# A change to a kernel

A Trainium2 kernel in Tile for eight cores. Each change is traced through the code before it is run; then its result is given, and at the end why.

## The inputs

From the reference program:

~~~python
kernel_name = 'mk_xattn_ffn_d2_seqx_r4_84fccd'
~~~

The reference program's inputs, by name, type and shape, before any split over the cores:

~~~text
x: bfloat16 [16, 128, 512]
ctx_512: bfloat16 [16, 128, 128]
L0_xattn_Wq: bfloat16 [512, 512]
L0_xattn_Wkv_expand: bfloat16 [1024, 128]
L0_xattn_Wout: bfloat16 [512, 512]
L0_ffn_Wg: bfloat16 [8, 512]
L0_ffn_W1: bfloat16 [8, 256, 512]
L0_ffn_W2: bfloat16 [8, 512, 256]
L0_ffn_W3: bfloat16 [8, 256, 512]
L0_ffn_bias: bfloat16 [8]
L1_ffn_gate_w: bfloat16 [2816, 512]
L1_ffn_down_w: bfloat16 [512, 1408]
L1_ffn_gate_norm_w: bfloat16 [512]
L1_ffn_down_norm_w: bfloat16 [1408]
~~~

## The kernel

This version passes the check below.

~~~python
from concourse import mybir
import concourse.bass as bass
from concourse.masks import make_identity
DT = mybir.dt
AF = mybir.ActivationFunctionType
ALU = mybir.AluOpType
AX = mybir.AxisListType
BF = DT.bfloat16
F32 = DT.float32
ALL = ("core_a", "core_b", "hbm")
GROUPS = [list(range(8))]
EPS = 1e-5
NEG = -1.0e30
MAGIC = 12582912.0
def input_shard_spec():
    return {
        "x": (ALL, None, None),
        "ctx_512": (ALL, None, None),
        "L1_ffn_gate_w": (ALL, None),
        "L1_ffn_down_w": (ALL, None),
    }
class Task:
    def __init__(self, gen, prio, ready):
        self.gen, self.prio, self.ready = gen, prio, ready
        self.done = None
        self.req = self.got = None
        self.eng, self.end = None, 0
class Order:
    LAT = 200
    LAT_SAME = 130
    TICK = 3413
    HANDICAP = {"dve": 700}
    T_WARM = 3000
    def __init__(self, banks):
        self.free = {}
        self.banks = {i: 0 for i in range(banks)}
        self.tasks = []
        self.cur = None
        self.cols = {}
        self.warm = None
    def spawn(self, gen, prio):
        t = Task(gen, prio, self.cur.ready + self.LAT if self.cur else 0)
        self.tasks.append(t)
        prev, self.cur = self.cur, t
        self._next(t)
        self.cur = prev
        return t
    def rel(self, *banks):
        for i in banks:
            self.banks[i] = self.cur.ready + self.LAT
    def _next(self, t):
        try:
            got, t.got = t.got, None
            t.req = t.gen.send(got)
        except StopIteration:
            t.done = t.ready + self.LAT
            self.tasks.remove(t)
    def start(self, t):
        k, v = t.req[:2]
        if k == "join":
            return max(t.ready, v.done) if v.done is not None else None
        if k == "until":
            return max(t.ready, v)
        lat = 0 if t.eng is None else self.LAT_SAME if k == t.eng else self.LAT
        st = max(t.ready, t.end + lat, self.free.get(k, 0))
        if len(t.req) > 2:
            n = t.req[2]
            return max(st, sorted(self.banks.values())[n - 1]) if len(self.banks) >= n else None
        return st
    def pick(self, *options):
        return min(options, key=lambda o: max(self.cur.ready + self.LAT, self.free.get(o[0], 0)) + o[1] + self.HANDICAP.get(o[0], 0))
    def pe_time(self, st, cols):
        i = int(st // self.TICK)
        self.cols[i] = self.cols.get(i, 0) + cols
        return cols * (0.53 if self.cols.get(i - 1, 0) > 3060 else 0.84)
    def keep_warm(self, st):
        t = max(self.free.get("pe", 0), self.T_WARM)
        while t + 500 < st:
            t += self.pe_time(t, 512)
            self.warm()
    def run(self):
        while self.tasks:
            best = None
            for t in self.tasks:
                st = self.start(t)
                if st is None:
                    continue
                key = (st + 60 * t.prio, t.prio)
                if best is None or key < best[0]:
                    best = (key, st, t)
            assert best is not None, "no chain can go on"
            _, st, t = best
            k, v = t.req[:2]
            if len(t.req) > 2:
                t.got = sorted(self.banks, key=self.banks.get)[:t.req[2]]
                for i in t.got:
                    del self.banks[i]
            if k in ("join", "until"):
                t.ready = st
            else:
                if k == "pe":
                    if self.warm:
                        self.keep_warm(st)
                    v = self.pe_time(st, v)
                self.free[k] = st + v
                t.eng, t.end = k, st + v
                t.ready = st + v
            self.cur = t
            self._next(t)
        self.cur = None
def kernel(tc, ins, outs):
    with (
        tc.sbuf_pool(name="const", bufs=1) as cp,
        tc.psum_pool(name="ps", bufs=1) as ps,
        tc.manual_schedule(),
    ):
        emit(tc, ins, outs, cp, ps)
def emit(tc, ins, outs, cp, ps):
    nc = tc.nc
    out = outs[0]
    od = Order(7)
    exps = set()
    def sb(shape, dt, name, tag=None, bufs=1):
        return cp.tile(shape, dt, name=name, tag=tag or name, bufs=bufs)
    x_all = sb([128, 2, 512], BF, "x_all")
    ctx_all = sb([128, 2, 128], BF, "ctx_all")
    wg_n = sb([8, 512], BF, "wg_n")
    bias_b = sb([128, 8], BF, "bias_b")
    gn_b = sb([128, 512], BF, "gn_b")
    dn_b = sb([128, 1408], BF, "dn_b")
    early = sb([128, 6144], BF, "early", tag="G0")
    wqT = early[:, 0:2048].rearrange("p (a f) -> p a f", a=4)
    woT = early[:, 2048:4096].rearrange("p (a f) -> p a f", a=4)
    wkvT = early[:, 4096:5120]
    kT = early[:, 5120:6144].rearrange("p (a f) -> p a f", a=4)
    ctxT = sb([128, 256], BF, "ctxT")
    gT = sb([128, 4, 352], BF, "gT")
    dT = sb([128, 11, 64], BF, "dT")
    junk = sb([128, 1408], BF, "junk", tag="hgn0")
    ld, ldt, ld2 = nc.sync.dma_start, nc.sync.dma_start_transpose, nc.scalar.dma_start
    ld(out=x_all[:], in_=ins["x"].rearrange("b s f -> s b f"))
    ldt(out=wqT, in_=ins["L0_xattn_Wq"][:, :])
    ldt(out=ctxT[:], in_=ins["ctx_512"].rearrange("b s l -> (b s) l"))
    ldt(out=wkvT, in_=ins["L0_xattn_Wkv_expand"][:, :])
    ld2(out=ctx_all[:], in_=ins["ctx_512"].rearrange("b s l -> s b l"))
    ldt(out=woT, in_=ins["L0_xattn_Wout"][:, :])
    ld2(out=wg_n[:], in_=ins["L0_ffn_Wg"][:, :])
    ld2(out=bias_b[:], in_=ins["L0_ffn_bias"][:].unsqueeze(0).broadcast_to([128, 8]))
    T_X, T_WQ, T_WKV, T_WO, T_WG = 3000, 5000, 6400, 8500, 5000
    T_L0 = 7900
    ident = sb([128, 128], BF, "ident")
    make_identity(nc, ident[:])
    ones_f = sb([128, 128], F32, "ones_f")
    nc.vector.memset(ones_f[:], 1.0)
    ab = sb([128, 2], F32, "ab")
    nc.vector.memset(ab[:], 0.0)
    mhalf = sb([128, 2], F32, "mhalf")
    nc.vector.memset(mhalf[:], -0.5)
    mask_qk = sb([128, 128], BF, "mask_qk")
    mask_kq = sb([128, 128], BF, "mask_kq")
    iota8 = sb([128, 2, 8], F32, "iota8")
    biasp = sb([128, 8], F32, "biasp")
    sel8 = sb([128, 8], F32, "sel8")
    sel = sb([128, 8, 128], BF, "sel")
    sel_e = sb([8, 8, 128], BF, "sel_e")
    nm0 = [[sb([128, 128], BF, f"nm0_{b}{u}") for u in range(2)] for b in range(2)]
    nm1 = [[sb([128, 128], BF, f"nm1_{b}{u}") for u in range(4)] for b in range(2)]
    v0 = [sb([128, 16, 33], BF, f"v0_{b}") for b in range(2)]
    v1 = [sb([128, 8, 17], BF, f"v1_{b}") for b in range(2)]
    cpad = [sb([128, 2, 4, 2, 2, 2, 16], BF, f"cpad{b}", tag=f"hg{b}") for b in range(2)]
    def const_early():
        yield ("pool", 400)
        nc.gpsimd.memset(mask_qk[:], 0.0)
        nc.gpsimd.affine_select(out=mask_qk[:], in_=mask_qk[:], compare_op=ALU.is_ge, fill=NEG,
                                base=0, pattern=[[-1, 128]], channel_multiplier=1)
        yield ("dve", 1300)
        nc.vector.tensor_reduce(sel8[:], ident[:].rearrange("p (j s) -> p s j", j=4)[:, 0:8, :], axis=AX.X, op=ALU.add)
        nc.vector.tensor_copy(sel[:], sel8[:].unsqueeze(2).broadcast_to([128, 8, 128]))
        nc.vector.tensor_copy(sel_e[:], ident[0:8, 0:8].unsqueeze(2).broadcast_to([8, 8, 128]))
        yield ("dve", 800)
        for b in range(2):
            for t in nm0[b]:
                nc.vector.memset(t[:].bitcast(F32), 0.0)
            nc.vector.memset(v0[b][:, :, 32:33], 1.0)
    def const_late():
        yield ("pool", 400)
        nc.gpsimd.memset(mask_kq[:], 0.0)
        nc.gpsimd.affine_select(out=mask_kq[:], in_=mask_kq[:], compare_op=ALU.is_ge, fill=NEG,
                                base=0, pattern=[[1, 128]], channel_multiplier=-1)
        yield ("pool", 240)
        for i in range(8):
            nc.gpsimd.memset(iota8[:, :, i:i + 1], float(i))
        for b in range(2):
            yield ("pool", 600)
            for t in nm1[b]:
                nc.gpsimd.memset(t[:], 0.0)
            nc.gpsimd.memset(v1[b][:, :, 16:17], 1.0)
            yield ("pool", 900)
            nc.gpsimd.memset(cpad[b][:], 0.0)
        yield ("until", 8000)
        for b in range(2):
            yield ("pool", 230)
            nc.gpsimd.tensor_copy(v1[b][:, :, 0:16], ctx_all[:, b, :].rearrange("p (h d) -> p h d", h=8))
            for i in range(2):
                for jj in range(2):
                    yield ("pool", 230)
                    nc.gpsimd.tensor_copy(cpad[b][:, i, :, :, jj, i, :],
                                          ctx_all[:, b, :].rearrange("p (c a d) -> p c a d", c=4, a=2))
    def bank(i, shape=(128, 512), dt=F32):
        return ps.tile(list(shape), dt, name=f"bk{i}", tag=f"bk{i}", bufs=1)
    warm_bank = bank(7)
    def warm():
        nc.tensor.matmul(warm_bank[:], ident[:], sel[:, 0:4, :], start=True, stop=True)
    od.warm = warm
    def evac(eng, dst, src):
        (nc.scalar.copy if eng == "act" else nc.vector.tensor_copy)(dst, src)
    def transp(dst_fn, src_fn, n, rows, eng="act"):
        for i0 in range(0, n, 4):
            m = min(4, n - i0)
            (k,) = yield ("pe", 128 * m, 1)
            t = bank(k, (128, 4, 128), BF)
            for i in range(m):
                nc.tensor.transpose(t[:, i, 0:rows], src_fn(i0 + i), ident[0:rows, 0:rows])
            yield (eng, 480 if eng == "act" else 331)
            evac(eng, dst_fn(i0, m), t[:, 0:m, 0:rows])
            od.rel(k)
    wgT = sb([128, 4, 8], BF, "wgT")
    def prep_kv():
        yield ("until", T_WKV)
        for m in range(0, 4, 2):
            (kb,) = yield ("pe", 512, 1)
            t = bank(kb)
            for i in range(2):
                nc.tensor.matmul(t[:, i * 256:(i + 1) * 256], wkvT[:, (m + i) * 128:(m + i + 1) * 128], ctxT[:], start=True, stop=True)
            yield ("act", 480)
            nc.scalar.copy(kT[:, m:m + 2, :], t[:].rearrange("p (a t) -> p a t", a=2))
            od.rel(kb)
        for b in range(2):
            od.spawn(prep_v(b), 1 + b)
    def prep_v(b):
        (kb,) = yield ("pe", 512, 1)
        t = bank(kb)
        nc.tensor.matmul(t[:], ctxT[:, b * 128:(b + 1) * 128], wkvT[:, 512:1024], start=True, stop=True)
        yield ("act", 480)
        nc.scalar.copy(v0[b][:, :, 0:32], t[:].rearrange("p (h d) -> p h d", h=16))
        od.rel(kb)
    def prep_wg():
        yield ("until", T_WG)
        (kb,) = yield ("pe", 100, 1)
        t = bank(kb, (128, 4, 8), BF)
        for c in range(4):
            nc.tensor.transpose(t[:, c, :], wg_n[:, c * 128:(c + 1) * 128], ident[0:8, 0:8])
        yield ("act", 80)
        nc.scalar.copy(wgT[:], t[:])
        od.rel(kb)
        yield ("pool", 80)
        nc.gpsimd.tensor_scalar(biasp[:], bias_b[:], 0.5, None, ALU.add)
    KP = [sb([128, 4, 2, 128], BF, f"KP{b}") for b in range(2)]
    def prep_l1():
        yield ("join", t_late)
        for b in range(2):
            cview = cpad[b][:].rearrange("p i c a jj ii d -> p i c (a jj ii d)")
            for i in range(2):
                (kb,) = yield ("pe", 512, 1)
                t = bank(kb, (128, 4, 128), BF)
                for c in range(4):
                    nc.tensor.transpose(t[:, c, :], cview[:, i, c, :], ident[:])
                yield ("act", 480)
                nc.scalar.activation(KP[b][:, :, i, :], t[:], AF.Copy, scale=0.25)
                od.rel(kb)
    gq = sb([128, 2, 4, 176], BF, "gq")
    dq = sb([128, 11, 64], BF, "dq")
    wmean = sb([128, 2], F32, "wmean")
    wscale = sb([128, 2], F32, "wscale")
    mysum = sb([128, 2], F32, "mysum")
    allsum = sb([128, 8, 2], F32, "allsum")
    gall, dall = [], []
    def quant_sums():
        yield ("until", T_D)
        yield ("act", 1400)
        nc.scalar.activation(junk[:], gT[:].rearrange("p a b -> p (a b)"), AF.Abs, accum_out=ab[:, 0:1])
        yield ("dve", 750)
        nc.vector.tensor_reduce(ab[:, 1:2], dT[:].rearrange("p a b -> p (a b)"), axis=AX.X, op=ALU.add, apply_absolute_value=True)
        (kb,) = yield ("pe", 30, 1)
        t = bank(kb)
        nc.tensor.matmul(t[:, 0:2], ones_f[:], ab[:], start=True, stop=True)
        yield ("dve", 70)
        nc.vector.tensor_copy(mysum[:], t[:, 0:2])
        od.rel(kb)
        yield ("pool", 1000)
        with tc.collective(replica_groups=GROUPS, shared_outs=[allsum[:]], sems=1) as cc:
            inc = cc.remote_dma_broadcast_einops(allsum[:], mysum[:], remote_sem=cc.sems[0], repeat="R p f -> S p R f")
            cc.wait_inc(cc.sems[0], inc, acquire=[allsum[:]])
    def quant_weights():
        yield ("join", t_sums)
        yield ("until", T_D + 7500)
        yield ("dve", 300)
        nc.vector.tensor_reduce(wmean[:], allsum[:].rearrange("p r f -> p f r"), axis=AX.X, op=ALU.add)
        nc.vector.tensor_scalar(wmean[:, 0:1], wmean[:, 0:1], 1.0 / (2816 * 512), 1e-5, ALU.mult, ALU.max)
        nc.vector.tensor_scalar(wmean[:, 1:2], wmean[:, 1:2], 1.0 / (1408 * 512), 1e-5, ALU.mult, ALU.max)
        nc.vector.reciprocal(wscale[:], wmean[:])
        for (d, src, i, n) in ((gq[:], gT[:].rearrange("p c (h n) -> p h c n", h=2), 0, 430), (dq[:], dT[:], 1, 250)):
            yield ("dve", n)
            nc.vector.tensor_scalar(d, src, wscale[:, i:i + 1], 192.0, ALU.mult, ALU.add)
            yield ("dve", n)
            nc.vector.tensor_scalar(d, d, 192.0, -1.0, ALU.subtract, ALU.max)
            yield ("dve", n)
            nc.vector.tensor_scalar(d, d, 1.0, None, ALU.min)
    def gather_weights():
        yield ("join", t_quant)
        yield ("pool", 200)
        gall.extend(sb([128, 8, 4, 176], BF, f"gall{h}", tag=f"G{h}") for h in range(2))
        dall.append(sb([128, 8, 11, 64], BF, "dall"))
        v = [g[:].rearrange("p r c n -> p r (c n)") for g in gall] + [dall[0][:].rearrange("p r c n -> p r (c n)")]
        src = [gq[:, h].rearrange("p c n -> p (c n)") for h in range(2)] + [dq[:].rearrange("p c n -> p (c n)")]
        with tc.collective(replica_groups=GROUPS, shared_outs=v, sems=3) as cc:
            incs = [cc.remote_dma_broadcast_einops(v[i], src[i], remote_sem=cc.sems[i], repeat="R p f -> S p R f") for i in range(3)]
            for i in range(3):
                cc.wait_inc(cc.sems[i], incs[i], acquire=[v[i]])
    EG = ((0,), (1,), (2, 3), (4, 5), (6, 7))
    w1T, w3T, w2T, T_E = {}, {}, {}, {}
    def load_moe():
        t0 = T_L0
        for g in EG:
            n, e0 = len(g), g[0]
            a = sb([128, 4, 256 * n], BF, f"w1T{e0}")
            ldt(out=a[:], in_=ins["L0_ffn_W1"][e0:e0 + n].rearrange("e f h -> (e f) h"))
            c = sb([128, 4, 256 * n], BF, f"w3T{e0}")
            ldt(out=c[:], in_=ins["L0_ffn_W3"][e0:e0 + n].rearrange("e f h -> (e f) h"))
            d = sb([128, 2, 512 * n], BF, f"w2T{e0}")
            ldt(out=d[:], in_=ins["L0_ffn_W2"][e0:e0 + n].rearrange("e f h -> (e f) h"))
            t0 += 3 * (896 * n + 280)
            for i, e in enumerate(g):
                w1T[e] = a[:, :, i * 256:(i + 1) * 256]
                w3T[e] = c[:, :, i * 256:(i + 1) * 256]
                w2T[e] = d[:, :, i * 512:(i + 1) * 512]
                T_E[e] = t0 + 900
    load_moe()
    ldt(out=gT[:], in_=ins["L1_ffn_gate_w"][:, :])
    ldt(out=dT[:], in_=ins["L1_ffn_down_w"][:, :])
    ld(out=gn_b[:], in_=ins["L1_ffn_gate_norm_w"][:].unsqueeze(0).broadcast_to([128, 512]))
    ld(out=dn_b[:], in_=ins["L1_ffn_down_norm_w"][:].unsqueeze(0).broadcast_to([128, 1408]))
    T_D = T_E[7] + 2600
    def sm(b, shape, name, dt=F32, bufs=2):
        return sb(shape, dt, f"{name}{b}", bufs=bufs)
    def ln_stats(b, xt):
        st = sm(b, [128, 6], "bnst")
        yield ("dve", 600)
        nc.vector.bn_stats(st[:], xt)
        mv = sm(b, [128, 2], "bnmv")
        yield ("dve", 75)
        nc.vector.bn_aggr(mv[:], st[:])
        return mv
    def layernorm(b, xt, src=None, after=None):
        mv = yield from ln_stats(b, xt if src is None else src)
        r = sm(b, [128, 2], "rstd")
        yield ("dve", 70)
        nc.vector.tensor_scalar(r[:, 1:2], mv[:, 1:2], EPS, None, ALU.add)
        yield ("pool", 510)
        nc.gpsimd.tensor_tensor(r[:, 0:1], r[:, 1:2], mhalf[:, 0:1], ALU.pow)
        if after:
            yield ("join", after)
        xn = sb([128, 512], BF, f"xn{b}")
        yield ("dve", 400)
        nc.vector.tensor_scalar(xn[:], xt, mv[:, 0:1], r[:, 0:1], ALU.subtract, ALU.mult)
        return xn
    def xT_of(b, xn, name, eng="act"):
        xnT = sb([128, 4, 128], BF, f"{name}{b}")
        yield from transp(lambda i0, m: xnT[:], lambda i: xn[:, i * 128:(i + 1) * 128], 4, 128, eng)
        return xnT
    def maxima(js, nm, S, ks):
        for jj, j in enumerate(js):
            yield ("dve", 600)
            nc.vector.tensor_reduce(nm[:, 32 * j:32 * j + 4], S[jj][:].rearrange("p (m k) -> p m k", m=4), axis=AX.X, op=ALU.max, negate=True)
            if jj == 0:
                od.rel(ks[0])
    def max_T(b, u, nm, k, pr):
        mT = sb([128, 128], BF, f"mT{b}{u}")
        t = bank(k, (128, 128), BF)
        def out():
            yield ("act", 160)
            nc.scalar.copy(mT[:], t[:])
            od.rel(k)
        yield ("pe", 128)
        nc.tensor.transpose(t[:], nm[:], ident[:])
        return mT, od.spawn(out(), pr)
    def sub_max(u, js, S, mT):
        yield ("pe", 600)
        for s in range(4):
            for jj, j in enumerate(js):
                r = slice(32 * j, 32 * j + 32)
                nc.tensor.matmul(S[jj][:, s * 128:(s + 1) * 128], sel[r, s, :], mT[r, :], start=False, stop=(s == 3), skip_group_check=True)
    def unit0(b, u, qT, P, o, pr):
        kb = kT[:, :, b * 128:(b + 1) * 128]
        js = (2 * u, 2 * u + 1)
        nm = nm0[b][u]
        def scores(left, right, m, stop):
            ks = yield ("pe", 1500, 2)
            S = [bank(k) for k in ks]
            for t in S:
                nc.tensor.matmul(t[:].rearrange("p (a t) -> p a t", a=4), ident[:], m[:].unsqueeze(1).broadcast_to([128, 4, 128]),
                                 start=True, stop=False, skip_group_check=True)
            for m in range(4):
                for jj, j in enumerate(js):
                    r = slice(32 * j, 32 * j + 32)
                    nc.tensor.matmul(S[jj][:, m * 128:(m + 1) * 128], left[r, m, :], right[r, m, :], start=False, stop=stop and m == 3, skip_group_check=True)
            return ks, S
        ks, S = yield from scores(qT, kb, mask_qk, True)
        yield from maxima(js, nm, S, ks)
        mT, tm = yield from max_T(b, u, nm, ks[1], pr)
        ks, S = yield from scores(kb, qT, mask_kq, False)
        yield ("join", tm)
        yield from sub_max(u, js, S, mT)
        for jj in range(2):
            yield ("act", 480)
            nc.scalar.activation(P[:, u, jj].rearrange("p m q -> p (m q)"), S[jj][:], AF.Exp)
        od.rel(ks[1])
        t = bank(ks[0])
        tv = t[:, 0:264].rearrange("p (m j d) -> p m j d", m=4, j=2)
        yield ("pe", 350)
        for m in range(4):
            for jj, j in enumerate(js):
                nc.tensor.matmul(tv[:, m, jj, :], P[:, u, jj, m, :], v0[b][:, 4 * m + j, :], start=True, stop=True)
        rc = sm(b, [128, 4, 2], "rc0")
        yield ("dve", 120)
        nc.vector.reciprocal(rc[:], tv[:, :, :, 32])
        yield ("dve", 340)
        nc.vector.tensor_tensor(o[:].rearrange("p (m j d) -> p m j d", m=4, j=4)[:, :, 2 * u:2 * u + 2, :], tv[:, :, :, 0:32],
                                rc[:].unsqueeze(3).broadcast_to([128, 4, 2, 32]), ALU.mult)
        od.rel(ks[0])
    def unit1(b, u, xnT, P, o1, x2, x3, pr):
        hf, pp = u // 2, u % 2
        js = (2 * pp, 2 * pp + 1)
        nm = nm1[b][u]
        ks = yield ("pe", 800, 2)
        S = [bank(k) for k in ks]
        for c2 in range(2):
            for jj, j in enumerate(js):
                r = slice(32 * j, 32 * j + 32)
                nc.tensor.matmul(S[jj][:, c2 * 256:(c2 + 1) * 256], xnT[r, hf * 2 + c2, :], KP[b][r, hf * 2 + c2, :, :], start=True, stop=True)
        yield from maxima(js, nm, S, ks)
        mT, tm = yield from max_T(b, u, nm, ks[1], pr)
        ks = yield ("pe", 800, 2)
        S = [bank(k) for k in ks]
        for s in range(4):
            c, i = hf * 2 + s // 2, s % 2
            for jj, j in enumerate(js):
                r = slice(32 * j, 32 * j + 32)
                nc.tensor.matmul(S[jj][:, s * 128:(s + 1) * 128], KP[b][r, c, i, :], xnT[r, c, :], start=(s == 0), stop=False, skip_group_check=True)
        yield ("join", tm)
        yield from sub_max(u, js, S, mT)
        for jj in range(2):
            yield ("act", 480)
            nc.scalar.activation(P[:, u, jj].rearrange("p m q -> p (m q)"), S[jj][:], AF.Exp)
        od.rel(ks[1])
        t = bank(ks[0])
        tv = t[:, 0:136].rearrange("p (c j i d) -> p c j i d", c=2, j=2, i=2)
        yield ("pe", 350)
        for c2 in range(2):
            for jj, j in enumerate(js):
                for i in range(2):
                    h = (hf * 2 + c2) * 8 + 2 * j + i
                    nc.tensor.matmul(tv[:, c2, jj, i, :], P[:, u, jj, c2 * 2 + i, :], v1[b][:, h // 4, :], start=True, stop=True)
        rc = sm(b, [128, 2, 4], "rc1")
        tw = t[:, 0:136].rearrange("p (c w d) -> p c w d", c=2, w=4)
        yield ("dve", 120)
        nc.vector.reciprocal(rc[:], tw[:, :, :, 16])
        yield ("dve", 210)
        exps.discard((b, u))
        part = lambda a: a[:].rearrange("p (c w d) -> p c w d", c=4, w=8)[:, 2 * hf:2 * hf + 2, 4 * pp:4 * pp + 4, :]
        nc.vector.tensor_tensor(part(o1), tw[:, :, :, 0:16], rc[:].unsqueeze(3).broadcast_to([128, 2, 4, 16]), ALU.mult)
        od.rel(ks[0])
        eng, n = od.pick(("pool", 320), ("dve", 200))
        yield (eng, n)
        (nc.gpsimd if eng == "pool" else nc.vector).tensor_tensor(part(x3), part(o1), part(x2), ALU.add)
    def router(b, xnT, ewB, pr):
        (kb,) = yield ("pe", 100, 1)
        t = bank(kb)
        for c in range(4):
            nc.tensor.matmul(t[:, 0:8], xnT[:, c, :], wgT[:, c, :], start=(c == 0), stop=(c == 3))
        rw = sm(b, [128, 8], "rw")
        yield ("act", 70)
        nc.scalar.activation(rw[:], t[:, 0:8], AF.Tanh, scale=0.5)
        od.rel(kb)
        sc, m8, i8, w8, s = (sm(b, [128, 8], n, DT.uint32 if n == "i8" else F32) for n in ("sc", "m8", "i8", "rwa", "rws"))
        oh, w = (sm(b, [128, 2, 8], n) for n in ("oh", "rwb"))
        yield ("dve", 77)
        nc.vector.scalar_tensor_tensor(sc[:], rw[:], 0.5, biasp[:], ALU.mult, ALU.add)
        yield ("dve", 77)
        nc.vector.max(m8[:], sc[:])
        yield ("dve", 77)
        nc.vector.max_index(i8[:], m8[:], sc[:])
        yield ("dve", 77)
        nc.vector.tensor_scalar(rw[:], rw[:], 1.00000012, None, ALU.add)
        yield ("dve", 77)
        nc.vector.tensor_tensor(oh[:], iota8[:], i8[:, 0:2].unsqueeze(2).broadcast_to([128, 2, 8]), ALU.is_equal)
        yield ("dve", 77)
        nc.vector.tensor_tensor(w[:], oh[:], rw[:].unsqueeze(1).broadcast_to([128, 2, 8]), ALU.mult)
        yield ("dve", 160)
        nc.vector.tensor_reduce(s[:, 0:1], w[:].rearrange("p k e -> p (k e)"), axis=AX.X, op=ALU.add)
        nc.vector.tensor_tensor(w8[:], w[:, 0, :], w[:, 1, :], ALU.add)
        yield ("dve", 77)
        nc.vector.reciprocal(s[:, 1:2], s[:, 0:1])
        ew = sm(b, [128, 8], "ew", BF)
        yield ("dve", 133)
        nc.vector.tensor_scalar(ew[:], w8[:], s[:, 1:2], None, ALU.mult)
        (kb,) = yield ("pe", 128, 1)
        tb = bank(kb, (8, 128), BF)
        nc.tensor.transpose(tb[:], ew[:], ident[:])
        ewT = sm(b, [8, 128], "ewT", BF)
        yield ("act", 160)
        nc.scalar.copy(ewT[:], tb[:])
        od.rel(kb)
        for g in range(2):
            (k,) = yield ("pe", 512, 1)
            t = bank(k)
            for i in range(4):
                nc.tensor.matmul(t[:, i * 128:(i + 1) * 128], sel_e[:, g * 4 + i, :], ewT[:], start=True, stop=True)
            yield ("act", 480)
            nc.scalar.copy(ewB[:, g * 4:(g + 1) * 4, :], t[:].rearrange("p (a t) -> p a t", a=4))
            od.rel(k)
    def expert_tail(b, e, t, kb, ewB, macc, rt, prev):
        th = sb([128, 256], F32, f"th{b}", bufs=3)
        yield ("act", 270)
        nc.scalar.activation(th[:], t[:, 0:256], AF.Tanh, scale=0.5)
        h3 = sb([128, 256], BF, f"h3{b}", bufs=4)
        def half3():
            yield ("act", 270)
            nc.scalar.activation(h3[:], t[:, 256:512], AF.Copy, scale=0.5)
        t3 = od.spawn(half3(), b + 1.1)
        sl = sb([128, 256], BF, f"sl{b}", bufs=4)
        yield ("dve", 335)
        nc.vector.scalar_tensor_tensor(sl[:], th[:], 1.0, t[:, 0:256], ALU.add, ALU.mult)
        yield ("join", t3)
        od.rel(kb)
        yield ("join", rt)
        g = sb([128, 2, 128], BF, f"g{b}", bufs=3)
        gw = sb([128, 2, 128], BF, f"gw{b}", bufs=3)
        for o, i, w in ((g, h3[:].rearrange("p (f t) -> p f t", f=2), ewB[:, e, :].unsqueeze(1).broadcast_to([128, 2, 128])),
                        (gw, g[:], sl[:].rearrange("p (f t) -> p f t", f=2))):
            eng, n = od.pick(("pool", 620), ("dve", 200))
            yield (eng, n)
            (nc.gpsimd if eng == "pool" else nc.vector).tensor_tensor(o[:], i, w, ALU.mult)
        if prev is not None:
            yield ("join", prev)
        if e == 0:
            macc.extend((yield ("pe", 1024, 1)))
            macc.append(bank(macc[0]))
        else:
            yield ("pe", 1024)
        for f in range(2):
            nc.tensor.matmul(macc[1][:], gw[:, f, :], w2T[e][:, f, :], start=(e == 0 and f == 0), stop=(e == 7 and f == 1))
    def act_quant(b, m, r):
        mm = sm(b, [128, 1], "mm")
        yield ("dve", 130)
        nc.vector.tensor_scalar(mm[:], m, r, 1e-5, ALU.mult, ALU.max)
        s = sm(b, [128, 1], "qs")
        yield ("dve", 75)
        nc.vector.reciprocal(s[:], mm[:])
        yield ("dve", 130)
        nc.vector.tensor_scalar(s[:], s[:], r, 127.0, ALU.mult, ALU.mult)
        return mm, s
    def quant_part(b, dst, src, s, qf, o, n):
        eng, ns = od.pick(("act", n + 150), ("dve", n // 2 + 60))
        yield (eng, ns)
        if eng == "act":
            nc.scalar.activation(qf[:, o:o + n], src[:, o:o + n], AF.Copy, scale=s[:], bias=MAGIC)
        else:
            nc.vector.tensor_scalar(qf[:, o:o + n], src[:, o:o + n], s[:], MAGIC, ALU.mult, ALU.add)
        yield ("dve", n // 2 + 60)
        nc.vector.tensor_scalar(dst[:, o:o + n], qf[:, o:o + n], MAGIC, 127.0, ALU.subtract, ALU.min)
    def batch(b, pr):
        yield ("until", T_X)
        xn = yield from layernorm(b, x_all[:, b, :])
        xnT = yield from xT_of(b, xn, "xnT", "dve")
        yield ("until", T_WQ)
        (kb,) = yield ("pe", 2048, 1)
        t = bank(kb)
        for m in range(4):
            for c in range(4):
                nc.tensor.matmul(t[:, m * 128:(m + 1) * 128], wqT[:, c, m * 128:(m + 1) * 128], xnT[:, c, :], start=(c == 0), stop=(c == 3))
        qT = sb([128, 4, 128], BF, f"qT{b}")
        yield ("act", 480)
        nc.scalar.activation(qT[:], t[:].rearrange("p (a t) -> p a t", a=4), AF.Copy, scale=32.0 ** -0.5)
        od.rel(kb)
        yield ("join", t_kv)
        P = sb([128, 2, 2, 4, 128], BF, f"P0{b}", tag=f"big{b}")
        o = sb([128, 512], BF, f"o0{b}")
        us = [od.spawn(unit0(b, u, qT, P, o, pr + 0.1 * u), pr + 0.1 * u) for u in range(2)]
        for u in us:
            yield ("join", u)
        oT = yield from xT_of(b, o, "oT", "act")
        yield ("until", T_WO)
        (kb,) = yield ("pe", 2560, 1)
        t = bank(kb)
        nc.tensor.matmul(t[:], ident[:], x_all[:, b, :], start=True, stop=False)
        for c in range(4):
            nc.tensor.matmul(t[:], oT[:, c, :], woT[:, c, :], start=False, stop=(c == 3))
        x1 = sb([128, 512], F32, f"x1_{b}", tag=f"xa{b}")
        def keep():
            yield ("act", 480)
            nc.scalar.copy(x1[:], t[:])
            od.rel(kb)
        tx = od.spawn(keep(), pr)
        xn = yield from layernorm(b, x1[:], t[:], tx)
        xnT = yield from xT_of(b, xn, "moe_xT", "act")
        ewB = sb([128, 8, 128], BF, f"ewB{b}")
        yield ("join", t_wg)
        rt = od.spawn(router(b, xnT, ewB, pr), pr - 8)
        macc = []
        prev = None
        tails = []
        for e in range(8):
            yield ("until", T_E[e])
            (kb,) = yield ("pe", 2048, 1)
            t = bank(kb)
            for wi, wT in enumerate((w1T[e], w3T[e])):
                for f in range(2):
                    s = wi * 2 + f
                    for c in range(4):
                        nc.tensor.matmul(t[:, s * 128:(s + 1) * 128], wT[:, c, f * 128:(f + 1) * 128], xnT[:, c, :], start=(c == 0), stop=(c == 3))
            prev = od.spawn(expert_tail(b, e, t, kb, ewB, macc, rt, prev), pr)
            tails.append(prev)
        yield ("join", prev)
        x2 = sb([128, 512], F32, f"x2_{b}", tag=f"xb{b}")
        yield ("dve", 600)
        nc.vector.tensor_tensor(x2[:], macc[1][:], x1[:], ALU.add)
        od.rel(macc[0])
        xn = yield from layernorm(b, x2[:])
        xnT = yield from xT_of(b, xn, "xnT", "act")
        yield ("join", t_l1)
        P = sb([128, 4, 2, 4, 128], BF, f"P1{b}", tag=f"big{b}")
        o1 = sb([128, 512], F32, f"o1{b}")
        x3 = sb([128, 512], F32, f"x3_{b}", tag=f"xa{b}")
        us = [od.spawn(unit1(b, u, xnT, P, o1, x2, x3, pr + 0.1 * u), pr + 0.1 * u) for u in range(4)]
        for u in us:
            yield ("join", u)
        yield ("join", t_gather)
        mv = yield from ln_stats(b, x3[:])
        def factor():
            yield ("dve", 70)
            nc.vector.tensor_scalar(rr[:, 1:2], mv[:, 1:2], 1.0 + EPS, EPS * EPS, ALU.mult, ALU.add)
            yield ("pool", 510)
            nc.gpsimd.tensor_tensor(rr[:, 0:1], rr[:, 1:2], mhalf[:, 0:1], ALU.pow)
        rr = sm(b, [128, 2], "rr")
        tf = od.spawn(factor(), pr)
        xg = sb([128, 512], F32, f"xg{b}")
        yield ("dve", 600)
        nc.vector.scalar_tensor_tensor(xg[:], x3[:], mv[:, 0:1], gn_b[:], ALU.subtract, ALU.mult)
        m = sm(b, [128, 1], "mx")
        yield ("dve", 600)
        nc.vector.tensor_reduce(m[:], xg[:], axis=AX.X, op=ALU.max, apply_absolute_value=True)
        yield ("join", tf)
        mm, s = yield from act_quant(b, m[:], rr[:, 0:1])
        qf = sb([128, 1408], F32, f"qf{b}", tag=f"big{b}")
        q = sb([128, 512], BF, f"q{b}", tag=f"o0{b}")
        yield from quant_part(b, q, xg, s, qf, 0, 512)
        cg = sm(b, [128, 1], "cg")
        yield ("dve", 130)
        nc.vector.tensor_scalar(cg[:], mm[:], wmean[:, 0:1], 1.0 / 127.0, ALU.mult, ALU.mult)
        cgs = sm(b, [128, 2], "cgs")
        yield ("dve", 260)
        nc.vector.tensor_scalar(cgs[:, 0:1], cg[:], 0.5, None, ALU.mult)
        nc.vector.tensor_scalar(cgs[:, 1:2], cg[:], cg[:], 0.5, ALU.mult, ALU.mult)
        qT = yield from xT_of(b, q, "oT", "act")
        hg = sb([128, 1408], BF, f"hgx{b}", tag=f"hg{b}")
        hgn = sb([128, 1408], BF, f"hgn{b}")
        jk = sb([128, 352], BF, f"jk{b}")
        ss = sm(b, [128, 4], "ss4")
        mx4 = sm(b, [128, 4], "mx4")
        def seg(R4):
            c = slice(R4 * 352, R4 * 352 + 352)
            def square():
                yield ("act", 440)
                nc.scalar.activation(jk[:], hg[:, c], AF.Square, accum_out=ss[:, R4:R4 + 1])
            sq = od.spawn(square(), pr + 0.5)
            yield ("pool", 720)
            nc.gpsimd.tensor_tensor(hgn[:, c], hg[:, c], dn_b[:, c], ALU.mult)
            yield ("dve", 430)
            nc.vector.tensor_reduce(mx4[:, R4:R4 + 1], hgn[:, c], axis=AX.X, op=ALU.max, apply_absolute_value=True)
            yield ("join", sq)
        def chunk_tail(t, kb, R4, h):
            o = R4 * 352 + h * 176
            if not exps:
                sl = sb([128, 176], F32, f"fth{b}", tag=f"th{b}", bufs=3)
                yield ("act", 300)
                nc.scalar.activation(sl[:], t[:, 0:176], AF.Silu, scale=cg[:])
                yield ("dve", 315)
                nc.vector.scalar_tensor_tensor(hg[:, o:o + 176], t[:, 176:352], cg[:], sl[:], ALU.mult, ALU.mult)
            else:
                th = sb([128, 176], F32, f"fth{b}", tag=f"th{b}", bufs=3)
                yield ("act", 300)
                nc.scalar.activation(th[:], t[:, 0:176], AF.Tanh, scale=cgs[:, 0:1])
                h3 = sb([128, 176], F32, f"fh3{b}", tag=f"fh3{b}", bufs=3)
                def half3():
                    yield ("act", 300)
                    nc.scalar.activation(h3[:], t[:, 176:352], AF.Copy, scale=cgs[:, 1:2])
                t3 = od.spawn(half3(), b + 1.1)
                sl = sb([128, 176], F32, f"fsl{b}", tag=f"fsl{b}", bufs=3)
                yield ("dve", 250)
                nc.vector.scalar_tensor_tensor(sl[:], th[:], 1.0, t[:, 0:176], ALU.add, ALU.mult)
                yield ("join", t3)
                eng, n = od.pick(("pool", 420), ("dve", 230))
                yield (eng, n)
                (nc.gpsimd if eng == "pool" else nc.vector).tensor_tensor(hg[:, o:o + 176], sl[:], h3[:], ALU.mult)
            od.rel(kb)
            if h == 1:
                yield from seg(R4)
        tails = []
        for h in range(2):
            for R4 in range(4):
                if len(tails) >= 3:
                    yield ("join", tails[-3])
                (kb,) = yield ("pe", 1408, 1)
                t = bank(kb)
                for gi in range(2):
                    for c in range(4):
                        nc.tensor.matmul(t[:, gi * 176:(gi + 1) * 176], qT[:, c, :], gall[h][:, R4 + 4 * gi, c, :], start=(c == 0), stop=(c == 3))
                tails.append(od.spawn(chunk_tail(t, kb, R4, h), pr))
        for t in tails:
            yield ("join", t)
        hv = sm(b, [128, 4], "hv")
        rh = sm(b, [128, 1], "rh")
        def factor2():
            yield ("dve", 77)
            nc.vector.tensor_reduce(hv[:, 0:1], ss[:], axis=AX.X, op=ALU.add)
            yield ("dve", 73)
            nc.vector.tensor_scalar(hv[:, 1:2], hv[:, 0:1], 1.0 / 1408.0, EPS, ALU.mult, ALU.add)
            yield ("pool", 510)
            nc.gpsimd.tensor_tensor(rh[:], hv[:, 1:2], mhalf[:, 0:1], ALU.pow)
        tf = od.spawn(factor2(), pr)
        yield ("dve", 77)
        nc.vector.tensor_reduce(hv[:, 2:3], mx4[:], axis=AX.X, op=ALU.max)
        yield ("join", tf)
        mm2, s = yield from act_quant(b, hv[:, 2:3], rh[:])
        hq = sb([128, 1408], BF, f"hq{b}", tag=f"w2T{2 + 2 * b}")
        hqT = sb([128, 11, 128], BF, f"hqT{b}", tag=f"w1T{2 + 2 * b}")
        def qpart(o, n):
            yield from quant_part(b, hq, hgn, s, qf, o, n)
            k = o // 128
            yield from transp(lambda i0, m: hqT[:, k:k + m, :], lambda i: hq[:, (k + i) * 128:(k + i + 1) * 128], n // 128, 128, "act")
        ts = [od.spawn(qpart(o, n), pr + 0.01 * o / 512) for o, n in ((0, 512), (512, 512), (1024, 384))]
        cd = sm(b, [128, 1], "cd")
        yield ("dve", 130)
        nc.vector.tensor_scalar(cd[:], mm2[:], wmean[:, 1:2], 1.0 / 127.0, ALU.mult, ALU.mult)
        res = sb([128, 2, 256], BF, f"res{b}", tag=f"xn{b}")
        for q_ in ts:
            yield ("join", q_)
        every = sb([128, 2, 8, 256], BF, f"every{b}", tag=f"big{b}")
        for hf in range(2):
            (kb,) = yield ("pe", 256 * 11, 1)
            t = bank(kb)
            for c in range(11):
                nc.tensor.matmul(t[:, 0:256].rearrange("p (r n) -> p r n", r=4), hqT[:, c, :], dall[0][:, 4 * hf:4 * hf + 4, c, :], start=(c == 0), stop=(c == 10))
            od.spawn(finish(b, hf, t, kb, cd, x3, res, every), pr)
    def finish(b, hf, t, kb, cd, x3, res, every):
        c = slice(256 * hf, 256 * hf + 256)
        yield ("dve", 400)
        nc.vector.scalar_tensor_tensor(res[:, hf, :], t[:, 0:256], cd[:], x3[:, c], ALU.mult, ALU.add)
        od.rel(kb)
        yield ("pool", 1000)
        with tc.collective(replica_groups=GROUPS, shared_outs=[every[:, hf]], sems=1) as cc:
            inc = cc.remote_dma_broadcast_einops(every[:, hf], res[:, hf, :], remote_sem=cc.sems[0], repeat="R p f -> S p R f")
            cc.wait_inc(cc.sems[0], inc, acquire=[every[:, hf]])
        nc.sync.dma_start(out=out.rearrange("(r b) s f -> b s r f", b=2)[b][:, :, c], in_=every[:, hf])
    od.spawn(const_early(), 0.5)
    t_late = od.spawn(const_late(), 4)
    t_kv = od.spawn(prep_kv(), 1)
    t_wg = od.spawn(prep_wg(), 3)
    t_l1 = od.spawn(prep_l1(), 5)
    t_sums = od.spawn(quant_sums(), -5)
    t_quant = od.spawn(quant_weights(), -5)
    t_gather = od.spawn(gather_weights(), 0)
    exps.update((b, u) for b in range(2) for u in range(4))
    for b in range(2):
        od.spawn(batch(b, 1 + b), 1 + b)
    od.run()
~~~

## The check

Each version is built for the chip and then run in the instruction-level simulator with its race detector on. The run must end, and the outputs must be finite and agree with the reference within bounds. A version can fail by a data race, a semaphore race, a deadlock, NaN or inf, wrong values, a read of memory that it has not written, or a refusal by the build. The simulator fills memory that was never written with NaN and refuses most reads of bytes that still belong to an earlier tile. Tile gives a tile its slot at its first write; tiles of one tag take their slots in the order in which the code first writes them, while other ready work may be reordered; a deadlock over slots is found when the kernel is built. The race detector takes semaphore waits and drains, with what follows from them, as order. Queue order serves between TensorE's matmuls and transposes, except in the row-tile case below; on another engine it does not order a compute instruction's write after an earlier compute instruction's read, whatever the distance. It also counts as data races, when nothing orders them, two engines on one PSUM bank and 32-partition quadrant, reads included; two matmuls from different row tiles of one tiling mode into one bank and quadrant; and two Pool instructions in which different Q7 cores both read or both write the same 16 partitions, the cores being counted from each operand's start partition. A wait on an engine's compute instruction covers its earlier compute instructions. Most reads of SBUF or PSUM bytes last written under another tensor's name are refused, padding included.

## Change 1, to the kernel above

~~~diff
--- before.py
+++ after.py
@@ -29,7 +29,9 @@
     LAT = 200
     LAT_SAME = 130
     TICK = 3413
-    HANDICAP = {"dve": 700}
+    WEIGHT = 30
+    YIELD = 0.0
+    HANDICAP = {"dve": 250}
     T_WARM = 3000
     def __init__(self, banks):
         self.free = {}
@@ -80,16 +82,15 @@
             self.warm()
     def run(self):
         while self.tasks:
-            best = None
-            for t in self.tasks:
-                st = self.start(t)
-                if st is None:
-                    continue
-                key = (st + 60 * t.prio, t.prio)
-                if best is None or key < best[0]:
-                    best = (key, st, t)
-            assert best is not None, "no chain can go on"
-            _, st, t = best
+            ready = [(st + self.WEIGHT * t.prio, t.prio, i, st) for i, t in enumerate(self.tasks) if (st := self.start(t)) is not None]
+            assert ready, "no chain can go on"
+            _, prio, i, st = min(ready)
+            k, v = self.tasks[i].req[:2]
+            if k in ("pe", "act", "dve", "pool"):
+                rivals = [r for r in ready if self.tasks[r[2]].req[0] == k and r[1] < prio and r[3] < st + self.YIELD * v]
+                if rivals:
+                    _, prio, i, st = min(rivals, key=lambda r: (r[1], r[3]))
+            t = self.tasks[i]
             k, v = t.req[:2]
             if len(t.req) > 2:
                 t.got = sorted(self.banks, key=self.banks.get)[:t.req[2]]
@@ -385,7 +386,7 @@
         nc.tensor.transpose(t[:], nm[:], ident[:])
         return mT, od.spawn(out(), pr)
     def sub_max(u, js, S, mT):
-        yield ("pe", 600)
+        yield ("pe", 720)
         for s in range(4):
             for jj, j in enumerate(js):
                 r = slice(32 * j, 32 * j + 32)
@@ -395,7 +396,7 @@
         js = (2 * u, 2 * u + 1)
         nm = nm0[b][u]
         def scores(left, right, m, stop):
-            ks = yield ("pe", 1500, 2)
+            ks = yield ("pe", 1740, 2)
             S = [bank(k) for k in ks]
             for t in S:
                 nc.tensor.matmul(t[:].rearrange("p (a t) -> p a t", a=4), ident[:], m[:].unsqueeze(1).broadcast_to([128, 4, 128]),
@@ -417,7 +418,7 @@
         od.rel(ks[1])
         t = bank(ks[0])
         tv = t[:, 0:264].rearrange("p (m j d) -> p m j d", m=4, j=2)
-        yield ("pe", 350)
+        yield ("pe", 520)
         for m in range(4):
             for jj, j in enumerate(js):
                 nc.tensor.matmul(tv[:, m, jj, :], P[:, u, jj, m, :], v0[b][:, 4 * m + j, :], start=True, stop=True)
@@ -455,7 +456,7 @@
         od.rel(ks[1])
         t = bank(ks[0])
         tv = t[:, 0:136].rearrange("p (c j i d) -> p c j i d", c=2, j=2, i=2)
-        yield ("pe", 350)
+        yield ("pe", 520)
         for c2 in range(2):
             for jj, j in enumerate(js):
                 for i in range(2):
~~~

### Trace

1. The diff, hunk by hunk.
 - Class constants: `WEIGHT = 30`, `YIELD = 0.0`, and `HANDICAP` for "dve" goes from 700 to 250. No buffer is named; only the emission order and `pick` results can move.
 - `run`: the search loop becomes a `ready` list, with `min(ready)` and a `rivals` override. It touches the order of all chains, hence the order of first writes per tag and the hand-out of banks bk0 to bk6.
 - `sub_max` 600 to 720, `scores` 1500 to 1740, and the two PV costs 350 to 520. These are estimated PE columns; no shape, index, tag or semaphore changes.

2. Does the new `run` work as Python? The comprehension's condition binds `st` by walrus before the element expression uses it, and `st` is not an iteration variable. `min(ready)` compares (key, prio, i, st). Index i is unique, so comparison ends there. The old strict `<` kept the first task in list order on a tie; i does the same. For "join", `v` is a Task, but `self.YIELD * v` runs only when k is an engine name. `t = self.tasks[i]` is taken before `_next` can remove anything. Sound.

3. Can `rivals` select anything? A rival needs `r[1] < prio` and `r[3] < st + 0.0 * v`, so a lower prio and an earlier start. Its key st + 30*prio would then be lower than the minimum, which is impossible. The override is dead. The effective change is 60 to 30 per prio unit, the handicap and the costs.

4. Does a `pick` now choose an illegal engine? With pool and DVE idle, an expert product compares pool 620 with DVE 200 + 250 = 450, so DVE wins; before it was 900 and pool won. The operands there are `h3`, `ewB`, `g` and `sl`, all SBUF, all from partition 0. In `unit1`, `part(o1)` and `part(x2)` are SBUF; in `chunk_tail`, `sl` and `h3` are SBUF. `quant_part` chooses ACT or DVE over `xg`/`hgn` and `qf`, also SBUF. Two SBUF inputs starting in one quadrant meet the Trainium skill's VectorE rule against hangs. Both branches stood in the code already and compute the same formula.

5. Does any read lose its writer? `sel` is written by `const_early`: pool start 0, then DVE at 600 (key 615), well before `T_WARM` 3000 where `warm` reads it. `nm0` and the ones column of `v0` follow about 1430 later, still before 3000. `v0[b][:, :, 0:32]` is the weak one, since `t_kv` does not cover `prep_v`. It is spawned as `prep_kv` ends, with prio 1+b, no greater than the units' pr + 0.1u, and an earlier list index. Its one matmul and copy precede a PV that comes only after two score passes, `maxima`, `max_T` and two Exps. `mask_kq` is on Pool at about 400 to 800 and read after the first score pass, beyond 6400. `KP`, `v1`, `iota8`: `prep_l1` has `yield ("join", t_late)` and the batch joins `t_l1`; iota8 is emitted before the wait to 8000. `wgT` is covered by `t_wg`, `gall`, `dall` and `wmean` by `t_gather`.

6. Tag G0: `gall0` takes the slot of `early`, though `gather_weights` joins only `t_quant`. Load times: 7900 + 2*3528 + 3*6216 = 33604; T_E[7] = 34504; T_D = 37104; quantising starts no earlier than 44604. The last `woT` read must precede each batch's experts and lies near 20000. The added PE cost is at most 4*(2*240 + 120 + 170) = 3080 columns, about 1.6 to 2.6 us. The margin absorbs it. Tag hgn0: `hgn0` comes after `t_gather`, which follows `t_sums`, where `junk` is written. Tags w1T2/w2T2: `hq0` and `hqT0` come after batch 0's layer-1 work; batch 1's experts are issued long before.

7. Can expert slots lock? `h3` and `sl` have 4 slots, and their readers follow `yield ("join", rt)`. If e=4's `half3` were emitted on ACT before the router's `ewB` copies, it would wait for e=0's product, which waits for copies behind it. Expert 4 is gated by T_E[4] = 7900 + 7056 + 2*6216 + 900 = 28288, and its `half3` needs one 2048-column PE step more, about 1085 warm. The router, summed from its yields, takes about 5500 uncontended. Batch 1 reaches it at roughly 22000, giving about 27500. Even with all experts ready, four 1085 steps plus the fifth and the tail's latency exceed 5500. Prio pr-8 still leads by 8*30 = 240. It holds, but these are estimates, not an exact schedule.

8. The `gw` slots (3): e=3's product may be emitted before e=0's `macc` matmul if PE is busy. That DVE write then waits for a PE instruction whose inputs are already written and which does not need e=3. This is delay, not a cycle, as long as nothing ahead of that matmul on PE waits for DVE work behind that write. `fth` tiles are bounded by `yield ("join", tails[-3])`.

9. Banks: is one released before its last read is emitted? In `keep`, `od.rel(kb)` follows the ACT copy, while `bn_stats(st, t)` reads the same bank. The release becomes usable about 200 + 480 + 200 = 880 after the Wout matmul; `bn_stats` can start at 200. `sorted(self.banks, key=self.banks.get)` hands out the longest-free bank first, so the newest release is taken last. DVE would have to hold `bn_stats` back by several jobs while all older banks were busy. Even then the values that the reader takes come only from matmuls emitted earlier. Other users release after their last reader: `expert_tail` joins `t3` first, and `maxima` releases ks[0] after its reduce.

10. Races: Tile's waits come from tile accesses, not from the order's estimates. The row-tile layout is unchanged: `S[jj]` takes only row group j besides the full-array mask matmul. Collectives are emitted alike on all cores, each with its own semaphores; only the order of the four `finish` calls can move.

11. Values: `exps` may flip chunks between Silu and Tanh. Silu gives u*cg*silu(cg*g); Tanh gives (th+1)*g * 0.5*cg*cg*u, the same quantity. ACT against DVE in `quant_part` differs in rounding only near ties.

12. Weighing: no certain fault was found. The riskiest place is the `h3`/`sl` ring against the late router, closed by T_E[4] = 28288 and the router's prio pr-8; the second is `bn_stats` against `keep`'s release. Both rest on time estimates with margin. A pass is forecast, with a build-time deadlock the likeliest alternative.

Verdict before the run: it passes the check (chance of passing: 83 in 100).

### Result

The version deadlocked.

~~~text
concourse.bass_interp.DeadlockException: Deadlock detected!
Tile sl0_793 (needed by I-813, InstTensorScalarPtr from kernel.py::534) is waiting for a slot of tag 'sl0' (without tag= or offset=, a tile's tag is its name) of pool 'const' (bufs=4); all of that tag's slots are held by sl0_690, sl0_719, sl0_751, sl0_764.
If the tiles on a line above must be live at the same time, raise bufs= for their tag or give some of them another tag.
Core 0, ins I-814, InstActivation from kernel.py::530 deadlocked waiting for instruction I-813, InstTensorScalarPtr from kernel.py::534 to complete in instruction I-814
Core 0, ins I-817, InstTensorTensor from kernel.py::544 deadlocked waiting for instruction I-813, InstTensorScalarPtr from kernel.py::534 to start in instruction I-817
Core 0, ins I-824, InstTensorTensor from kernel.py::544 deadlocked waiting for instruction I-817, InstTensorTensor from kernel.py::544 to start in instruction I-824
Core 0, ins I-832, InstTensorTensor from kernel.py::544 deadlocked waiting for instruction I-817, InstTensorTensor from kernel.py::544 to complete in instruction I-832
Core 0, ins I-833, InstActivation from kernel.py::526 deadlocked waiting for instruction I-814, InstActivation from kernel.py::530 to start in instruction I-833
Core 0, ins I-855, InstTensorCopy from kernel.py::217 deadlocked waiting for instruction I-833, InstActivation from kernel.py::526 to start in instruction I-855
Core 0, ins I-857, InstTensorTensor from kernel.py::544 dead
~~~

## Trying a fix

Four older tiles hold all slots of `sl0`, and I-813, batch 0's fifth `sl` write, needs one. I-817, a product of line 544, waits for I-813 to start; I-832 waits for I-817 to complete. An old `sl` slot is freed only by its `gw` product, emitted after `yield ("join", rt)`. Likely I-817 is an early `g` and I-832 its `gw`: a cycle. Step 7 named this ring but trusted T_E[4] and a router estimate. Nothing in the code bounds the lead; `WEIGHT = 30` halves the router's, 480 to 240, and is likely the trigger along with the new handicap and costs. The repair can order tails by emission. `h3` has four slots, `g` and `gw` three, so joining the tail three back covers every ring; more `sl` buffers would not. The message is cut after I-857.

~~~diff
--- before.py
+++ after.py
@@ -613,4 +613,6 @@
         tails = []
         for e in range(8):
+            if len(tails) >= 3:
+                yield ("join", tails[-3])
             yield ("until", T_E[e])
             (kb,) = yield ("pe", 2048, 1)
~~~

Expert e is now emitted only after tail e-3 has emitted its products and its `macc` matmul, so every reader that frees a `g`, `gw`, `h3` or `sl` slot precedes the next write to it. Pending experts still release their score banks before joining `rt`, so no bank cycle appears. The join adds no tile. The remaining risk is that the shifted order exposes another ring or a late first write elsewhere; that is less likely than a pass. Chance of passing: 84 in 100.

The patched version passed the check.

The run confirms that the order of emission was the fault; the patched version was not run on a chip. The patch cures the fault but adds more order than `sl` and `h3` need: with four slots, a join four back suffices. Expert 3's first matmuls now wait for the router and expert 0's `macc` matmul, an overlap given up.

## Why change 1 failed

The rule comes from the stated slot rule and the message: a tile waits for a slot at its first write, so neither the last reader of the old tile nor anything that it waits for may stand behind that write on an in-order queue. Before the change, `HANDICAP` 700 priced an idle VectorE at 900 against Pool's 620, and the router led by 480. Both favoured a safe order; neither guaranteed it. Which edit sufficed was not run.

On a chip. The build stops while the instructions are being ordered, so no program exists and nothing reaches a chip.

The trace in hindsight. Step 7 went wrong. It named the `h3`/`sl` ring, but followed only `half3` on ACT and closed the matter with time estimates: a router of "about 5500 uncontended" and PE steps of 1085. Those figures order nothing.

Step 4 had already found that the change moves idle-time products from Pool to VectorE, the very queue that writes `sl`, yet treated this only as operand legality. Joining steps 4 and 7 shows the danger: the `sl` writer shares a queue with products, and a product issued second may be the slot's last reader or the `g` that this reader needs. The message shows I-817 waiting for I-813 to start and I-832 waiting for I-817 to complete; it does not print on which engine I-832 runs.

Step 7's "Prio pr-8 still leads by 8*30 = 240" also passed over the halving. Step 12 repeated the closure by estimates. The join in the patched version supplies the order that the estimates only assumed.

To carry over. When a change to cost or priority constants can put a ring tile's last reader, or something that reader waits for, behind the ring's next write on a queue, look for a `join` or other dependency that issues that reader first, at a distance no greater than `bufs`. Estimated times do not replace it.
